# A change to a kernel

A Trainium2 kernel in Tile. Each change is traced through the code before it is run; then its result is given, and at the end why.

## The inputs

From the reference program:

~~~python
kernel_name = 'mk_conv_seq_d4_conv_nhwc256_015a15'
~~~

The reference program's inputs, by name, type and shape:

~~~text
x: float32 [4, 64, 256, 256]
L0_conv_z: float32 [1, 256, 33]
L0_conv_Xw1: float32 [33, 64]
L0_conv_Xb1: float32 [64]
L0_conv_Xw2: float32 [64, 64]
L0_conv_Xb2: float32 [64]
L0_conv_Xw3: float32 [64, 64]
L0_conv_Xb3: float32 [64]
L0_conv_Xwo: float32 [64, 64]
L0_conv_Xfreq: float32 [1, 64]
L0_conv_Yw1: float32 [33, 64]
L0_conv_Yb1: float32 [64]
L0_conv_Yw2: float32 [64, 64]
L0_conv_Yb2: float32 [64]
L0_conv_Yw3: float32 [64, 64]
L0_conv_Yb3: float32 [64]
L0_conv_Ywo: float32 [64, 64]
L0_conv_Yfreq: float32 [1, 64]
L0_conv_bias: float32 [64]
L1_conv_z: float32 [1, 256, 33]
L1_conv_Xw1: float32 [33, 64]
L1_conv_Xb1: float32 [64]
L1_conv_Xw2: float32 [64, 64]
L1_conv_Xb2: float32 [64]
L1_conv_Xw3: float32 [64, 64]
L1_conv_Xb3: float32 [64]
L1_conv_Xwo: float32 [64, 64]
L1_conv_Xfreq: float32 [1, 64]
L1_conv_Yw1: float32 [33, 64]
L1_conv_Yb1: float32 [64]
L1_conv_Yw2: float32 [64, 64]
L1_conv_Yb2: float32 [64]
L1_conv_Yw3: float32 [64, 64]
L1_conv_Yb3: float32 [64]
L1_conv_Ywo: float32 [64, 64]
L1_conv_Yfreq: float32 [1, 64]
L1_conv_bias: float32 [64]
L2_conv_v: float32 [2, 1, 1, 256, 256]
L2_conv_conv_w: float32 [2, 64, 64]
L2_conv_tau: float32 [2, 1, 1, 256, 256]
L3_conv_z: float32 [1, 256, 33]
L3_conv_Xw1: float32 [33, 64]
L3_conv_Xb1: float32 [64]
L3_conv_Xw2: float32 [64, 64]
L3_conv_Xb2: float32 [64]
L3_conv_Xw3: float32 [64, 64]
L3_conv_Xb3: float32 [64]
L3_conv_Xwo: float32 [64, 64]
L3_conv_Xfreq: float32 [1, 64]
L3_conv_Yw1: float32 [33, 64]
L3_conv_Yb1: float32 [64]
L3_conv_Yw2: float32 [64, 64]
L3_conv_Yb2: float32 [64]
L3_conv_Yw3: float32 [64, 64]
L3_conv_Yb3: float32 [64]
L3_conv_Ywo: float32 [64, 64]
L3_conv_Yfreq: float32 [1, 64]
L3_conv_bias: float32 [64]
~~~

## The kernel

This version passes the check below.

~~~python
import math
import numpy as np
import concourse.bass as bass
import concourse.tile as tile
from concourse import mybir
from concourse._compat import with_exitstack
F32 = mybir.dt.float32
F32R = mybir.dt.float32r
AF = mybir.ActivationFunctionType
ALU = mybir.AluOpType
PSUM = bass.MemoryType.PSUM
DRAM = bass.MemoryType.DRAM
B, C, S, EMB, ORD = 4, 64, 256, 33, 64
P = 128
ROW = S + P
GT = 4
BUFS = {"res": 1, "y": 3, "co": 2}
INV_2PI = float(np.float32(1.0 / (2.0 * math.pi)))
MAGIC = float(1.5 * 2.0**23)
C1 = 6.28125
C2 = 2028.0 / 2.0**20
C3 = float(np.float32(2.0 * math.pi - C1 - C2))
PI_IN = float(np.nextafter(np.float32(math.pi), np.float32(0)))
def ap(t, offset, dims):
    return bass.AP(tensor=t.tensor, offset=t.offset + offset, ap=dims)
@with_exitstack
def conv_seq_kernel(ctx, tc, x, fz, fw, bias, decay, haar, haar_row, factors, vt, taut, wmix, out):
    nc = tc.nc
    const = ctx.enter_context(tc.tile_pool(name="const", bufs=1))
    dram = ctx.enter_context(tc.tile_pool(name="dram", bufs=1, space=DRAM))
    zpool = ctx.enter_context(tc.tile_pool(name="zpool", bufs=1))
    tp = ctx.enter_context(tc.tile_pool(name="toep", bufs=5))
    io = ctx.enter_context(tc.tile_pool(name="io", bufs=2))
    mx = ctx.enter_context(tc.tile_pool(name="mx", bufs=2))
    psm = ctx.enter_context(tc.tile_pool(name="psm", bufs=4, space=PSUM))
    psx = ctx.enter_context(tc.tile_pool(name="psx", bufs=2, space=PSUM))
    hbt = const.tile([P, P], F32, name="hbt")
    hb = const.tile([P, P], F32R, name="hb")
    hbr = const.tile([P, P], F32R, name="hbr")
    hrow = const.tile([P, 2, P], F32, name="hrow")
    hsinv, ident = hrow[:, 0, :], hrow[:, 1, :]
    wb = const.tile([P, 2, P], F32, name="wb")
    bsb = const.tile([P, 3, C], F32, name="bsb")
    z = zpool.tile([P, 2, S, C], F32, name="z")
    sd = zpool.tile([P, 8, 2, 2, P], F32, name="sd")
    keep = [dram.tile([C, P, 2, 2, P], F32, name=f"keep{b}") for b in range(B)]
    coef = [dram.tile([2, C, P, S], F32, name=f"coef{b}") for b in range(B)]
    scales = dram.tile([S // 4 // GT, P, 2, GT, 16], F32, name="scales")
    pads = [dram.tile([C, 2, ROW], F32, name=f"pad{layer}") for layer in range(3)]
    late = dram.tile([B, C, P, 2, S], F32, name="late")
    room = z.rearrange("p h r c -> p (h r c)")
    free = [0]
    def part(n, parts=P):
        free[0] += n
        return room[:parts, free[0] - n : free[0]]
    dsb = part(S + 1)
    def filters(layer, queue):
        fz_sb, fw_sb = part(S + P, EMB), part(3 * P + 4)
        par = 3 * P
        st = {}
        def load():
            nc.sync.dma_start(fz_sb, fz[layer])
            queue.dma_start(fw_sb, fw[layer])
        def begin(n):
            ps = bank(f"fp{layer}_{n}").rearrange("p m s -> p (m s)")[:, :S]
            if n == 0:
                nc.tensor.matmul(ps, fz_sb[:, S:], fz_sb[:, :S], start=True, stop=True)
            else:
                nc.tensor.matmul(ps, fw_sb[:, (n - 1) * P : n * P], st["h"], start=True, stop=True)
            u, k = st["u"], st["k"] = part(S), part(S)
            nc.vector.tensor_scalar(
                u, ps, fw_sb[:, par + n : par + n + 1], fw_sb[:, par + 3 : par + 4], ALU.add, ALU.mult
            )
            nc.vector.tensor_scalar(k, u, INV_2PI, MAGIC, ALU.mult, ALU.add)
            nc.vector.tensor_scalar(k, k, -MAGIC, None, ALU.add)
        def finish(n):
            u, k, h = st["u"], st["k"], part(S)
            for c in (C1, C2, C3):
                nc.vector.scalar_tensor_tensor(u, k, -c, u, ALU.mult, ALU.add)
            nc.vector.tensor_scalar(u, u, PI_IN, -PI_IN, ALU.min, ALU.max)
            nc.scalar.activation(h, u, AF.Sin)
            st["h"] = h
        def end():
            ps = bank(f"fo{layer}").rearrange("p m s -> p (m s)")[:, :S]
            nc.tensor.matmul(ps, fw_sb[:, 2 * P : 3 * P], st["h"], start=True, stop=True)
            f = part(ROW)
            nc.vector.memset(f[:, S:], 0.0)
            nc.vector.scalar_tensor_tensor(f[:, :S], ps, dsb[:, S:], dsb[:, :S], ALU.mult, ALU.mult)
            for axis, queue in enumerate((nc.scalar, nc.sync)):
                queue.dma_start(pads[layer][:, axis, :], f[axis * C : (axis + 1) * C])
            st["f"] = f
        def warm(n):
            ps = psx.tile([P, 2, S], F32, name=f"warm{layer}", tag="mix")
            for i in range(n):
                nc.tensor.matmul(ps[:, i % 2, :], st["f"][:, :P], st["f"][:, :S], start=True, stop=True)
        steps = [(lambda n=n, do=do: do(n)) for n in range(3) for do in (begin, finish)]
        return [load, *steps, end, warm]
    def constants():
        signs = part(P)
        nc.sync.dma_start(hbt, haar[0])
        nc.sync.dma_start(signs, haar[1])
        nc.sync.dma_start(hrow, haar_row)
        nc.vector.memset(wb, 0.0)
        for r in range(2):
            nc.sync.dma_start(wb[r * C : (r + 1) * C, r, :], wmix)
        nc.scalar.copy(hb, signs)
        nc.scalar.copy(hbr, hbt)
    def tables():
        free[0] = S + 1
        vts, fac = (part(2 * 16 * S // 4).rearrange("p (i g k) -> p i g k", i=2, k=16) for _ in range(2))
        def load():
            nc.sync.dma_start(vts[:, 0], vt)
            nc.sync.dma_start(vts[:, 1], taut)
            nc.sync.dma_start(fac, factors)
        def scale(i):
            nc.vector.tensor_mul(vts[:, i], vts[:, i], fac[:, i])
            nc.sync.dma_start(
                scales[:, :, i].rearrange("n p g j -> p n (g j)"), vts[:, i].rearrange("p (n g) j -> p n (g j)", g=GT)
            )
        return [load, lambda: scale(0), lambda: scale(1)]
    def toeplitz(layer, c, name):
        t = tp.tile([P, 2, S], F32, name=name, tag="toep")
        nc.sync.dma_start(t, ap(pads[layer], c * 2 * ROW, [[1, P], [ROW, 2], [1, S]]))
        return t
    def bank(name):
        return psm.tile([P, 2, S], F32, name=name, tag="mm")
    def contract(ps, src, t):
        for m in range(2):
            nc.tensor.matmul(ps[:, m, :], src[:, 0, m * P : (m + 1) * P], t[:, ::-1], start=True, stop=False)
            nc.tensor.matmul(ps[:, m, P:], src[:, 1, m * P : (m + 1) * P], t[:, : P - 1 : -1], start=False, stop=True)
    def first(b, st, key, layer, new):
        def run(c):
            s = st[c]
            ps = bank(f"p{new}_{b}_{c}")
            contract(ps, s[key], s[layer][:, 0, :])
            a = io.tile([P, 2, S], F32, name=f"{new}_{b}_{c}", tag="mid")
            nc.scalar.copy(a, ps)
            s[new] = a
        return run
    def second(b, st, key, layer, res, new, tag, ahead=None):
        def run(c):
            s = st[c]
            if ahead is not None:
                s[ahead] = toeplitz(ahead, c, f"t{ahead}_{b}_{c}")
            ps = bank(f"p{new}_{b}_{c}")
            contract(ps, s[key], s[layer][:, 1, :])
            y = io.tile([P, 2, S], F32, name=f"{new}_{b}_{c}", tag=tag, bufs=BUFS[tag])
            nc.vector.scalar_tensor_tensor(y, s[res], bsb[:, layer, c : c + 1], ps, ALU.mult, ALU.add)
            s[new] = y
        return run
    def butterfly(b):
        d = mx.tile([P, 2, C], F32, name=f"bfly_{b}", tag="mag")
        nc.vector.tensor_sub(d, z[:, :, 0, :], z[:, :, 1, :])
        nc.vector.tensor_add(z[:, :, 0, :], z[:, :, 0, :], z[:, :, 1, :])
        nc.vector.tensor_copy(z[:, :, 1, :], d)
    events = []
    def at(tick, place, run, unit):
        events.append((tick, place, len(events), run, unit))
    def stream(stages, ticks):
        for unit, tick in enumerate(ticks):
            for s, stage in enumerate(stages):
                if stage is not None:
                    at(tick + s, -s, stage, unit)
    def convolutions(b, ticks, in_parts=(), border=None):
        st = {}
        def after(tick, n):
            return tick if border is None or tick < border or n < C // 4 - 2 else border + 3 * (tick - border)
        def load(c):
            xt = io.tile([P, 2, S], F32, name=f"x_{b}_{c}", tag="in", bufs=3)
            nc.sync.dma_start(xt, x[b, c].rearrange("(k p) w -> p k w", p=P))
            st[c] = {"x": xt, 0: toeplitz(0, c, f"t0_{b}_{c}")}
        last_second = second(b, st, "a1", 1, "y0", "y1", "res")
        def pairs(c):
            last_second(c)
            v = st.pop(c)["y1"].rearrange("p k (w e) -> p k w e", e=2)
            t = sd[:, c % 8]
            nc.vector.tensor_add(t[:, :, 0, :], v[:, :, :, 0], v[:, :, :, 1])
            nc.vector.tensor_sub(t[:, :, 1, :], v[:, :, :, 0], v[:, :, :, 1])
            nc.scalar.dma_start(keep[b][c], t)
        def levels(steps):
            def run(n):
                t = sd[:, n % 2 * 4 : n % 2 * 4 + 4]
                for step in steps:
                    v = t[:, :, :, 0, :].rearrange("p c k (w e) -> p (c k) w e", e=2 * step)
                    even, odd = v[:, :, :, 0], v[:, :, :, step]
                    nc.vector.tensor_sub(odd, even, odd)
                    nc.vector.scalar_tensor_tensor(even, even, 2.0, odd, ALU.mult, ALU.subtract)
            return run
        parts = {}
        def split(c):
            w = parts[c] = mx.tile([P, 2, 2, S], F32R, name=f"sp_{b}_{c}", tag="sp", bufs=1)
            t = sd[:, c % 8].rearrange("p k e w -> p k (e w)")
            nc.scalar.copy(w[:, 0], t)
            nc.vector.tensor_tensor(w[:, 1], t, w[:, 0].bitcast(F32), ALU.subtract)
        def down(c):
            ps = bank(f"pz_{b}_{c}")
            flat = "p k w -> p (k w)"
            if c in in_parts:
                for i in range(2):
                    nc.tensor.matmul(
                        ps.rearrange(flat), hbr, parts[c][:, i].rearrange(flat), start=(i == 0), stop=(i == 1)
                    )
            else:
                nc.tensor.matmul(
                    ps.rearrange(flat), hbt, sd[:, c % 8].rearrange("p k e w -> p (k e w)"), start=True, stop=True
                )
            t = io.tile([P, 2, S], F32, name=f"co_{b}_{c}", tag="co", bufs=BUFS["co"])
            nc.scalar.copy(t, ps)
            nc.sync.dma_start(coef[b][:, c].rearrange("k p w -> p k w"), t)
        stream(
            [load, first(b, st, "x", 0, "a0"), second(b, st, "a0", 0, "x", "y0", "y", ahead=1), first(b, st, "y0", 1, "a1"), pairs],
            ticks,
        )
        for n in range(C // 4):
            end = ticks[4 * n + 3] + 4
            for s, steps in enumerate([(1,), (2, 4), (8, 16, 32, 64)]):
                at(after(end + 1 + s, n), 1, levels(steps), n)
            for j in range(4):
                if 4 * n + j in in_parts:
                    at(after(end + 3 + j, n), 2, split, 4 * n + j)
                at(after(end + 4 + j, n), 2, down, 4 * n + j)
        return after(ticks[-1] + 11, C // 4 - 1)
    def mixing(b, start, n_act):
        st = {}
        def load(g):
            f = mx.tile([P, 2, S], F32, name=f"f_{b}_{g}", tag="f", bufs=3)
            nc.sync.dma_start(f, coef[b].rearrange("k c p w -> (k c) p w")[:, 2 * g : 2 * g + 2])
            st[g] = {"f": f}
            if g % GT == 0:
                t = mx.tile([P, 2, GT, 16], F32, name=f"vt_{b}_{g}", tag="vt")
                nc.sync.dma_start(t, scales[g // GT])
                st["vt", g // GT] = t
        def scale(g, i):
            return st["vt", g // GT][:, i, g % GT, :]
        def over(g, i, n):
            return scale(g, i)[:, :n].unsqueeze(2).to_broadcast([P, n, C])
        def mix(g):
            f = st[g]["f"]
            ps = psx.tile([P, 2, 2, S], F32, name=f"px_{b}_{g}", tag="mix")
            for q in range(2):
                for h in range(2):
                    nc.tensor.matmul(
                        ps[:, h, q, :],
                        f[:, q, h * P : (h + 1) * P],
                        wb.rearrange("p r n -> p (r n)"),
                        start=True,
                        stop=True,
                    )
            if g == 0:
                one, two = ps[:, :, 0, :P], ps[:, :, 0, P:]
                d = mx.tile([P, 2, P], F32, name=f"d_{b}", tag="mag")
                nc.vector.tensor_copy(d, two)
                nc.vector.tensor_sub(two, one, d)
                nc.vector.tensor_add(one, one, d)
            f4 = mx.tile([P, 16, C], F32, name=f"f4_{b}_{g}", tag="f4")
            px = ps.rearrange("p h q (r i o) -> p (h q r i) o", r=2, i=2)
            n = 16 - n_act
            nc.vector.tensor_tensor(f4[:, :n], px[:, :n], over(g, 0, n), ALU.mult)
            for j in range(n, 16):
                nc.scalar.mul(f4[:, j], px[:, j], scale(g, 0)[:, j : j + 1])
            st[g]["f4"] = f4
        def shrink(g):
            f4 = st[g]["f4"]
            mag = mx.tile([P, 16, C], F32, name=f"mag_{b}_{g}", tag="mag")
            nc.scalar.activation(mag, f4, AF.Abs)
            nc.scalar.activation(f4, f4, AF.Sign)
            nc.vector.tensor_sub(mag, mag, over(g, 1, 16))
            st[g]["mag"] = mag
        def signed(g):
            mag = st[g]["mag"]
            nc.vector.scalar_tensor_tensor(mag, mag, 0.0, st[g]["f4"], ALU.max, ALU.mult)
        def add(g):
            parts = st.pop(g)["mag"].rearrange("p (h r i) o -> p h r i o", h=2, i=2)
            nc.vector.tensor_add(z[:, :, 4 * g : 4 * g + 4, :], parts[:, :, :, 0, :], parts[:, :, :, 1, :])
        for g in range(S // 4):
            at(start + g - 2, 0, load, g)
            for s, stage in enumerate([mix, shrink, signed, add]):
                at(start + g + s, -1 - s, stage, g)
    def inverse(b, start, put_off):
        st = {}
        def fetch(c):
            if c == 0:
                butterfly(b)
            r = mx.tile([P, 2, 2, P], F32, name=f"r_{b}_{c}", tag="f", bufs=3)
            nc.sync.dma_start(r, keep[b][c])
            a = mx.tile([P, 2, 2, P], F32, name=f"zc_{b}_{c}", tag="mag")
            nc.scalar.copy(a, z[:, :, :, c].rearrange("p h (i k) -> p h k i", k=2))
            st[c] = {"r": r, "z": a}
        def rows(c):
            a = st[c]["z"]
            ps = psm.tile([P, 2, 2, P], F32, name=f"pw_{b}_{c}", tag="mm")
            for m in range(2):
                nc.tensor.matmul(ps[:, m, 0, :], a[:, 0, m, :], hsinv, start=True, stop=True)
                nc.tensor.transpose(ps[:, m, 1, :], a[:, 1, m, :], ident)
            w = mx.tile([P, 2, 2, 2, P], F32R, name=f"w_{b}_{c}", tag="f4")
            nc.scalar.copy(w[:, 0], ps)
            nc.vector.tensor_tensor(w[:, 1], ps, w[:, 0].bitcast(F32), ALU.subtract)
            st[c]["w"] = w
            if c not in put_off:
                st[c][2] = toeplitz(2, c, f"t2_{b}_{c}")
        def cols(c):
            ps = psm.tile([P, 2, 2, P], F32, name=f"pu_{b}_{c}", tag="mm")
            flat = "p m e w -> p (m e w)"
            for i in range(2):
                nc.tensor.matmul(
                    ps.rearrange(flat), hb, st[c]["w"][:, i].rearrange(flat), start=(i == 0), stop=(i == 1)
                )
            t = io.tile([P, 2, 2, P], F32, name=f"t_{b}_{c}", tag="res", bufs=BUFS["res"])
            nc.vector.scalar_tensor_tensor(t, st[c]["r"], 0.5, ps, ALU.mult, ALU.add)
            u = io.tile([P, 2, S], F32, name=f"u_{b}_{c}", tag="y", bufs=BUFS["y"])
            v = u.rearrange("p m (w e) -> p m w e", e=2)
            nc.vector.tensor_add(v[:, :, :, 0], t[:, :, 0, :], t[:, :, 1, :])
            nc.vector.tensor_sub(v[:, :, :, 1], t[:, :, 0, :], t[:, :, 1, :])
            st[c]["u"] = u
        ends = last(b, st, nc.scalar)
        for c in range(C):
            at(start + c, -1, fetch, c)
            at(start + c + 1, -9, rows, c)
            at(start + c + 2, -8, cols, c)
            if c in put_off:
                at(start + c + 3, -5, lambda c: nc.scalar.dma_start(late[b, c], st.pop(c)["u"]), c)
            else:
                for s, stage in enumerate(ends):
                    at(start + c + 3 + s, s - 7, stage, c)
    def last(b, st, queue):
        return [
            first(b, st, "u", 2, "a3"),
            second(b, st, "a3", 2, "u", "y3", "co"),
            lambda c: queue.dma_start(out[b, c].rearrange("(k p) w -> p k w", p=P), st.pop(c)["y3"]),
        ]
    def convolution(which, ticks):
        for (b, c), tick in zip(which, ticks):
            st = {}
            def load(c, b=b, st=st):
                u = io.tile([P, 2, S], F32, name=f"v_{b}_{c}", tag="in", bufs=3)
                nc.sync.dma_start(u, late[b, c])
                st[c] = {"u": u, 2: toeplitz(2, c, f"t2_{b}_{c}")}
            for s, stage in enumerate([load, *last(b, st, nc.sync)]):
                at(tick + s, -s, stage, c)
    def spread(begin, end, n=C):
        return [begin + i * (end - begin - 1) // (n - 1) for i in range(n)]
    put_off = [c for c in range(C) if c % 5 in (2, 4)]
    one, two, three = filters(0, nc.scalar), filters(1, nc.scalar), filters(2, nc.sync)
    one[0]()
    nc.sync.dma_start(dsb, decay)
    two[0]()
    nc.sync.dma_start(bsb, ap(bias, 0, [[0, P], [C, 3], [1, C]]))
    for do in (one[1], one[2], two[1], one[3], one[4], two[2], one[5], one[6], two[3], one[7], *two[4:7]):
        do()
    one[8](6)
    two[7]()
    two[8](9)
    for tick, do in enumerate([constants, None, None, *three[:-1], *tables()], 4):
        if do is not None:
            at(tick, 3, lambda unit, do=do: do(), 0)
    groups = S // 4
    ready = convolutions(0, range(C), in_parts=range(C))
    ahead = C
    start = ready + 3
    for b in range(B):
        mixing(b, start, 12 if b + 1 < B else 8)
        end = start + groups + 3
        if b + 1 < B:
            ready = convolutions(b + 1, spread(ahead, end + 2), in_parts=range(0, C, 2 if b == 0 else 1), border=end)
        else:
            convolution(
                [(i, c) for i in range(B - 1) for c in sorted(put_off)], spread(start - 2, end + 2, (B - 1) * len(put_off))
            )
        inverse(b, end, put_off if b + 1 < B else ())
        start = max(end + C, ready + 3)
        ahead = start - 3
    for _, _, _, stage, unit in sorted(events, key=lambda e: e[:3]):
        stage(unit)
def _haar_order():
    down = np.zeros((P, 2), np.int64)
    for q in range(2):
        down[0, q] = q
        n = 1
        while n < P:
            down[n : 2 * n, q] = 2 * n + q * n + np.arange(n)
            n *= 2
    local = np.zeros(P, np.int64)
    n = 1
    while n < P:
        length = P // n
        local[length // 2 :: length] = n + np.arange(n)
        n *= 2
    along = np.concatenate([local, P + np.arange(P)])
    return down.reshape(-1), along, local
def _haar_local():
    h = np.zeros((P, P))
    h[0] = 1.0 / 16.0
    n = 1
    while n < P:
        length = P // n
        for i in range(n):
            h[n + i, i * length : i * length + length // 2] = length**-0.5
            h[n + i, i * length + length // 2 : (i + 1) * length] = -(length**-0.5)
        n *= 2
    return h.astype(np.float32)
def _decay():
    t = np.linspace(0.0, 1.0, S)
    deltas = np.linspace(math.log(0.01) / 1.5, math.log(0.01) / 0.3, C)
    d = np.exp(-t[None, :] * np.abs(deltas)[:, None]).astype(np.float32)[:, ::-1]
    scale = np.repeat(np.array([1.0 / (2 * S), 1.0], np.float32), C)
    return np.concatenate([np.tile(d, (2, 1)), scale[:, None]], axis=1)
def kernel(**inputs):
    import concourse.bacc as _bacc
    from concourse.bass_utils import run_bass_kernel_spmd as _run
    g = {k: np.asarray(v) for k, v in inputs.items()}
    def lay(a):
        return np.ascontiguousarray(a)
    layers = ("L0", "L1", "L3")
    fz, fw = [], []
    for n in layers:
        fz.append(np.concatenate([g[f"{n}_conv_z"][0, ::-1].T, g[f"{n}_conv_Xw1"], g[f"{n}_conv_Yw1"]], axis=1))
        w = np.zeros((2, ORD, 3 * P + 4), np.float32)
        for i, a in enumerate("XY"):
            for k, name in enumerate(("w2", "w3", "wo")):
                w[i, :, k * P + i * ORD : k * P + (i + 1) * ORD] = g[f"{n}_conv_{a}{name}"]
            for k, name in enumerate(("b1", "b2", "b3", "freq")):
                w[i, :, 3 * P + k] = g[f"{n}_conv_{a}{name}"].reshape(ORD)
        fw.append(w.reshape(P, 3 * P + 4))
    down, along, level = _haar_order()
    def coefficients(a):
        a = a.reshape(2, S, S)[:, down][:, :, along]
        return lay(a.reshape(2, S // 4, 4, 2, P).transpose(4, 1, 3, 2, 0).reshape(P, S // 4, 16))
    local = _haar_local()
    half = (local * np.where(np.arange(P) == 0, math.sqrt(2.0), 1.0)[:, None]).astype(np.float32)
    scaled = (half * np.float32(math.sqrt(0.5)))[level]
    rows = np.repeat(np.abs(local).max(axis=1), 2).reshape(1, S // 4, 1, 4, 1)
    signs = np.sign(local)
    factors = np.stack(
        [
            (rows**power * np.stack([first, np.full(P, second)], axis=1).reshape(P, 1, 2, 1, 1) * np.ones((1, 2))).reshape(
                P, S // 4, 16
            )
            for power, first, second in ((2, np.abs(scaled).max(axis=1), 0.5), (1, np.ones(P), math.sqrt(0.5)))
        ],
        axis=1,
    ).astype(np.float32)
    arrays = {
        "x": lay(g["x"]),
        "fz": lay(np.stack(fz)),
        "fw": lay(np.stack(fw)),
        "bias": lay(np.stack([g[f"{n}_conv_bias"] for n in layers])),
        "decay": _decay(),
        "haar": lay(np.stack([signs.T, signs])),
        "haar_row": lay(np.stack([scaled, np.eye(P, dtype=np.float32)], axis=1)),
        "factors": lay(factors),
        "vt": coefficients(g["L2_conv_v"]),
        "taut": coefficients(g["L2_conv_tau"]),
        "wmix": lay(g["L2_conv_conv_w"].transpose(2, 0, 1).reshape(C, 2 * C)),
    }
    nc = _bacc.Bacc("TRN2", target_bir_lowering=False, num_devices=1)
    args = [
        nc.dram_tensor(f"in_{n}", a.shape, mybir.dt.from_np(a.dtype), kind="ExternalInput").ap()
        for n, a in arrays.items()
    ]
    args.append(nc.dram_tensor("out_y", (B, C, S, S), F32, kind="ExternalOutput").ap())
    with tile.TileContext(nc) as tc:
        conv_seq_kernel(tc, *args)
    r = _run(nc, [{f"in_{n}": a for n, a in arrays.items()}], core_ids=[0])
    return r.results[0]["out_y"]
~~~

## The check

Each version is built for the chip and then run in the instruction-level simulator with its race detector on. The run must end, and the outputs must be finite and agree with the reference within bounds. A version can fail by a data race, a semaphore race, a deadlock, NaN or inf, wrong values, a read of memory that it has not written, or a refusal by the build. The simulator fills memory that was never written with NaN and refuses most reads of bytes that still belong to an earlier tile. Tile gives a tile its slot at its first write; tiles of one tag take their slots in the order in which the code first writes them, while other ready work may be reordered; a deadlock over slots is found when the kernel is built.

## Change 1, to the kernel above

~~~diff
--- before.py
+++ after.py
@@ -14,6 +14,7 @@
 P = 128
 ROW = S + P
 GT = 4
+EARLY = 8
 BUFS = {"res": 1, "y": 3, "co": 2}
 INV_2PI = float(np.float32(1.0 / (2.0 * math.pi)))
 MAGIC = float(1.5 * 2.0**23)
@@ -34,7 +35,6 @@
     mx = ctx.enter_context(tc.tile_pool(name="mx", bufs=2))
     psm = ctx.enter_context(tc.tile_pool(name="psm", bufs=4, space=PSUM))
     psx = ctx.enter_context(tc.tile_pool(name="psx", bufs=2, space=PSUM))
-    hbt = const.tile([P, P], F32, name="hbt")
     hb = const.tile([P, P], F32R, name="hb")
     hbr = const.tile([P, P], F32R, name="hbr")
     hrow = const.tile([P, 2, P], F32, name="hrow")
@@ -96,7 +96,7 @@
         steps = [(lambda n=n, do=do: do(n)) for n in range(3) for do in (begin, finish)]
         return [load, *steps, end, warm]
     def constants():
-        signs = part(P)
+        signs, hbt = part(P), part(P)
         nc.sync.dma_start(hbt, haar[0])
         nc.sync.dma_start(signs, haar[1])
         nc.sync.dma_start(hrow, haar_row)
@@ -161,10 +161,14 @@
             for s, stage in enumerate(stages):
                 if stage is not None:
                     at(tick + s, -s, stage, unit)
-    def convolutions(b, ticks, in_parts=(), border=None):
+    def convolutions(b, ticks, borders=()):
         st = {}
         def after(tick, n):
-            return tick if border is None or tick < border or n < C // 4 - 2 else border + 3 * (tick - border)
+            for border in borders:
+                left = sum(t < border + 2 for t in ticks) // 4
+                if left - 2 <= n < left and tick >= border:
+                    return border + 3 * (tick - border)
+            return tick
         def load(c):
             xt = io.tile([P, 2, S], F32, name=f"x_{b}_{c}", tag="in", bufs=3)
             nc.sync.dma_start(xt, x[b, c].rearrange("(k p) w -> p k w", p=P))
@@ -195,15 +199,8 @@
         def down(c):
             ps = bank(f"pz_{b}_{c}")
             flat = "p k w -> p (k w)"
-            if c in in_parts:
-                for i in range(2):
-                    nc.tensor.matmul(
-                        ps.rearrange(flat), hbr, parts[c][:, i].rearrange(flat), start=(i == 0), stop=(i == 1)
-                    )
-            else:
-                nc.tensor.matmul(
-                    ps.rearrange(flat), hbt, sd[:, c % 8].rearrange("p k e w -> p (k e w)"), start=True, stop=True
-                )
+            for i in range(2):
+                nc.tensor.matmul(ps.rearrange(flat), hbr, parts[c][:, i].rearrange(flat), start=(i == 0), stop=(i == 1))
             t = io.tile([P, 2, S], F32, name=f"co_{b}_{c}", tag="co", bufs=BUFS["co"])
             nc.scalar.copy(t, ps)
             nc.sync.dma_start(coef[b][:, c].rearrange("k p w -> p k w"), t)
@@ -216,8 +213,7 @@
             for s, steps in enumerate([(1,), (2, 4), (8, 16, 32, 64)]):
                 at(after(end + 1 + s, n), 1, levels(steps), n)
             for j in range(4):
-                if 4 * n + j in in_parts:
-                    at(after(end + 3 + j, n), 2, split, 4 * n + j)
+                at(after(end + 3 + j, n), 2, split, 4 * n + j)
                 at(after(end + 4 + j, n), 2, down, 4 * n + j)
         return after(ticks[-1] + 11, C // 4 - 1)
     def mixing(b, start, n_act):
@@ -339,7 +335,8 @@
                 at(tick + s, -s, stage, c)
     def spread(begin, end, n=C):
         return [begin + i * (end - begin - 1) // (n - 1) for i in range(n)]
-    put_off = [c for c in range(C) if c % 5 in (2, 4)]
+    put_off = [[c for c in range(C) if c % 5 in (2, 4)]] * 2 + [range(2, C, 3), ()]
+    deferred = [(b, c) for b in range(B) for c in put_off[b]]
     one, two, three = filters(0, nc.scalar), filters(1, nc.scalar), filters(2, nc.sync)
     one[0]()
     nc.sync.dma_start(dsb, decay)
@@ -354,21 +351,32 @@
         if do is not None:
             at(tick, 3, lambda unit, do=do: do(), 0)
     groups = S // 4
-    ready = convolutions(0, range(C), in_parts=range(C))
-    ahead = C
-    start = ready + 3
+    ready = [convolutions(0, range(C))]
+    begin = C
+    start = ready[0] + 3
+    ends, ahead = [], []
     for b in range(B):
-        mixing(b, start, 12 if b + 1 < B else 8)
-        end = start + groups + 3
+        ends.append(start + groups + 3)
+        mixing(b, start, 12 if b + 1 < B else 7)
+        if b == 0:
+            ahead = spread(begin, ends[0] + 2)
+            ready.append(convolutions(1, ahead, borders=ends))
+        elif b == 1:
+            ahead = spread(begin, ends[1] + 2, C + EARLY)
+            ready.append(convolutions(2, ahead[:C], borders=ends))
+            ahead = ahead[C:]
+        elif b == 2:
+            more = spread(begin, ends[2] + 2, C - EARLY)
+            ready.append(convolutions(3, ahead + more, borders=ends[1:]))
+            free = sorted(set(range(begin, ends[2] + 2)) - set(more))
+            convolution(deferred[: len(free)], free)
+            deferred = deferred[len(free) :]
+        else:
+            convolution(deferred, spread(start - 2, ends[3] + 2, len(deferred)))
+        inverse(b, ends[b], put_off[b])
         if b + 1 < B:
-            ready = convolutions(b + 1, spread(ahead, end + 2), in_parts=range(0, C, 2 if b == 0 else 1), border=end)
-        else:
-            convolution(
-                [(i, c) for i in range(B - 1) for c in sorted(put_off)], spread(start - 2, end + 2, (B - 1) * len(put_off))
-            )
-        inverse(b, end, put_off if b + 1 < B else ())
-        start = max(end + C, ready + 3)
-        ahead = start - 3
+            start = max(ends[b] + C, ready[b + 1] + 3)
+            begin = start - 3
     for _, _, _, stage, unit in sorted(events, key=lambda e: e[:3]):
         stage(unit)
 def _haar_order():
~~~

### Trace

1. The diff, in order.
- `EARLY = 8`: a new constant, used to split ticks.
- `hbt` leaves the `const` pool and becomes `part(P)` inside `constants()`, so it lives in `room`, which aliases `z`.
- `convolutions` loses `in_parts`; `border` becomes a list `borders`, and `after` stretches the last two groups before each border.
- `down` always uses the two-matmul form with `hbr` and `parts[c]`; `split` runs for every c (tag "sp", bufs=1).
- `put_off` becomes a list per batch; `deferred` lists the (b, c) pairs.
- The driver loop changes: conv 1 alone, conv 2 on the first 64 of 72 ticks, conv 3 with 8 early ticks plus 56, and some deferred units placed in the unused ticks, held in a variable `free`. The buffer to watch is `sd` (8 slots, shared by all batches).

2. `hbt` removal. Its remaining reader is `nc.scalar.copy(hbr, hbt)` in `constants()`, after `nc.sync.dma_start(hbt, haar[0])`. `down` now reads `hbr`, F32R as before. The writer precedes the reader under the local name, so this closes, provided `part` returns sane ranges (step 6).

3. `sp` ring, one buffer. For one group, `split` of unit j is at `end+3+j` and `down` at `end+4+j`, both at place 2. `down` of j-1 was appended before `split` of j, so at a shared tick `down` comes first. The matmuls reading slot j-1 precede the new write; no slot deadlock. The hardware operands are F32R by F32R, an already used form.

4. Ticks by hand.
- Conv 0: ticks 0..63, `ready[0]` = 63+11 = 74; start = 77; `ends[0]` = 77+64+3 = 144.
- Conv 1: `spread(64, 146)` = 64 + i*81//63, last 145. All are below 146, so left = 16 and n = 14, 15 are stretched. `ready[1]` = 144 + 3*(156-144) = 180. Start = max(208, 183) = 208, begin = 205.
- b = 1: `ends[1]` = 208+67 = 275. `spread(205, 277, 72)` = 205 + i*71//71 = 205+i. Conv 2 takes 205..268; `ahead` keeps 269..276.
- Conv 2 borders are [144, 275]. For 144, left = 0, so no n matches. For 275, left = 64//4 = 16, so n = 14, 15 are stretched from tick 275. `ready[2]` = 275 + 3*(279-275) = 287. Start = 339, begin = 336, `ends[2]` = 406.
- Conv 3: ticks 269..276, then `spread(336, 408, 56)` = 336 + i*71//55.

5. Is each `sd` slot consumed by `split` before the next `pairs` writes it? `pairs(c)` writes `sd[:, c % 8]` at tick+4, place -4, and is never passed through `after`; `split` reads `sd[:, c % 8]` at place 2.
- First trip, conv 0: c=0 has split at 3+4+3 = 10; c=8 has pairs at 12. It closes.
- Middle, conv 2 group 14 (c=56..59): end = 264+4 = 268, splits at 271..274; conv 3 c=0..3 have pairs at 273..276. Each split is two ticks earlier. It closes.
- Conv 2 group 15 (c=60..63, slots 4..7): end = 268+4 = 272. The levels fall at 273, 274, 275. Splits at 275..278 are stretched to 275, 278, 281, 284. Conv 3 c=4..7 have load ticks 273..276, so pairs at 277, 278, 279, 280 into slots 4..7.
- Slot 4: split 275, pairs 277; safe. Slot 5: split(61) and pairs(5) are both at 278, but the sort puts place -4 before place 2, so pairs writes first. Slot 6: pairs at 279, split(62) at 281. Slot 7: pairs at 280, split(63) at 284.
So for c=61, 62, 63 the code overwrites the slot with batch 3's channels 5, 6, 7 before `split` copies it. Tile follows code order between the write and the read, so nothing races: `split` simply reads the newer data, and `down` stores it into `coef[2][:, 61..63]`. Batch 3's group 1 levels only come at 293, so these are also unlevelled values. They are finite and belong to the wrong image.

6. The name `free`. `conv_seq_kernel` has `free = [0]`, and `part` does `free[0] += n`. In the driver, same function scope, b = 2 executes `free = sorted(set(range(begin, ends[2] + 2)) - set(more))`. Is `part` still called after that? Yes: `constants` and the steps of `three` run in the final event loop. `more` holds 336, 337, 338, 339 and then 336 + 284//55 = 341, so `free[0]` is 340, in place of the 4353 that `tables()` left there.
- `signs` becomes 340..468 and `hbt` 468..596. The old contents, of filter one, were last used earlier in code order.
- `three`: n=0 takes u 596..852, k 852..1108, h 1108..1364. n=1 takes u 1364..1620, k 1620..1876, h 1876..2132. n=2 takes u 2132..2388, k 2388..2644.
- `fz_sb` and `fw_sb` of `three` were allotted at creation: one begins at 257, each takes 384+388 = 772, so three has `fz_sb` 1801..2185 and `fw_sb` 2185..2573.
- n=1 damages only `fz_sb`, already consumed in `begin(0)`. In n=2, the matmul reads `fw_sb[:, P:2*P]` first, and the first `tensor_scalar` reads its scalars at 2569..2573 while writing u up to 2388. Then k is written over 2388..2573, which covers the `wo` columns 2441..2569.
- `end()` does `nc.tensor.matmul(ps, fw_sb[:, 2 * P : 3 * P], st["h"], ...)`: it now reads rounded phase integers instead of `wo`. The filter of layer 2 is wrong, and `pads[2]` feeds the `toeplitz(2, ...)` of every output channel. The numbers stay finite.

7. Do tile dependencies make either overlap a race or a NaN? Both are same-tensor accesses in code order on tracked tiles, and the bytes were written each time: `sd` by `pairs`, `fw_sb` columns by k. So neither G nor B arises from them.

8. Remaining places. `deferred` holds 25+25+21 = 71 pairs; 16 go to the free ticks and 55 into b = 3. The first 16 are batch 0, whose `late` writes begin after tick 144, before 336. Tag rings: deferred and conv 3 loads use disjoint ticks, so at most one "in" unit enters per tick with three buffers; "mid" has a0 and a1 live at once, two buffers; "toep" peaks within five. No deadlock appears. SBUF shrinks by `hbt`.

9. Weighing. Two independent faults, both fixed by code order and present on every schedule: layer 2's output weights are overwritten through the rebound `free`, and three channels of batch 2's coefficients come from batch 3. Neither breaks the build, stalls or yields NaN. The forecast is a complete run with finite, plainly wrong outputs.

Verdict before the run: it gives wrong values (chance of passing: 3 in 100).

### Result

The version deadlocked.

~~~text
DeadlockException: Deadlock detected!
Tile vt_2_8_18074 (needed by I-18075, InstDMACopy from kernel.py::227) is waiting for a slot of tag 'vt' of pool 'mx' (bufs=2); all of that tag's slots are held by vt_2_0_17538, vt_2_4_17824.
Tile x_3_10_17590 (needed by I-17591, InstDMACopy from kernel.py::174) is waiting for a slot of tag 'in' of pool 'io' (bufs=3); all of that tag's slots are held by x_3_7_15445, x_3_8_17495, x_3_9_17540.
Tile u_1_1_15517 (needed by I-15518, InstTensorTensor from kernel.py::308) is waiting for a slot of tag 'y' of pool 'io' (bufs=3); all of that tag's slots are held by u_1_0_15464, y0_3_5_15432, y0_3_6_15491.
Tile r_1_5_15654 (needed by I-15655, InstDMACopy from kernel.py::281) is waiting for a slot of tag 'f' of pool 'mx' (bufs=3); all of that tag's slots are held by r_1_2_15493, r_1_3_15553, r_1_4_15615.
Tile y1_3_5_15532 (needed by I-15533, InstTensorScalarPtr from kernel.py::148) is waiting for a slot of tag 'res' of pool 'io' (bufs=1); all of that tag's slots are held by t_1_1_15515.
Tile t2_1_5_15666 (needed by I-15667, InstDMACopy from kernel.py::123) is waiting for a slot of tag 'toep' of pool 'toep' (bufs=5); all of that tag's slots are held by t1_3_6_15484, t1_3_7_15544, t2_1_0_15406, t2_1_1_15457, t2_1_3_15574.
Tile zc_1_6_15686 (needed by I-15687, InstTensorCopy from kernel.py::283) is waiting for a slot of tag 'mag' of pool 'mx' (bufs=2); all of that tag's slots are held by zc_1_4_15617, zc_1_5_15656.
If the tiles on a line above must be live at the same time, raise bufs= for their tag or give some of them another tag.
  line 469, in kernel: with tile.TileContext(nc) as tc:
~~~

## Trying a fix

With `EARLY = 8`, 72 units fill ticks 205 to 276 without a gap. At tick 278, place -8, `t_1_1` holds the only `res` slot and needs `u_1_1`. The `y` slots hold `u_1_0`, `y0_3_5` and `y0_3_6`. `y0_3_5` ends with `y1_3_5`, which waits for `res`. The passing kernel left tick 275 empty. A repair needs that gap; another `y` buffer costs 2048 bytes, where about 1280 appear left. `EARLY = 4` restores ticks 268 to 274 and 276. The slips of steps 5 and 6 need mending too: stretched group 14 would split slots 2 and 3 after the new `pairs`, and `free` must not be rebound.

~~~diff
--- before.py
+++ after.py
@@ -15,5 +15,5 @@
 ROW = S + P
 GT = 4
-EARLY = 8
+EARLY = 4
 BUFS = {"res": 1, "y": 3, "co": 2}
 INV_2PI = float(np.float32(1.0 / (2.0 * math.pi)))
@@ -167,5 +167,5 @@
             for border in borders:
                 left = sum(t < border + 2 for t in ticks) // 4
-                if left - 2 <= n < left and tick >= border:
+                if left - 1 <= n < left and tick >= border:
                     return border + 3 * (tick - border)
             return tick
@@ -369,7 +369,7 @@
             more = spread(begin, ends[2] + 2, C - EARLY)
             ready.append(convolutions(3, ahead + more, borders=ends[1:]))
-            free = sorted(set(range(begin, ends[2] + 2)) - set(more))
-            convolution(deferred[: len(free)], free)
-            deferred = deferred[len(free) :]
+            gaps = sorted(set(range(begin, ends[2] + 2)) - set(more))
+            convolution(deferred[: len(gaps)], gaps)
+            deferred = deferred[len(gaps) :]
         else:
             convolution(deferred, spread(start - 2, ends[3] + 2, len(deferred)))
~~~

Tick 275 is empty again, so `y0_3_2` ends before `u_1_1` is needed. Group 14 of batch 2 splits at 274 to 277, before `pairs` at 276, 277, 278 and 280; group 15 keeps slots 4 to 7 untouched until 340. `part` keeps its counter at 4353. The main risk is the border at 406, where a deferred unit takes the gap: it uses no `y` or `res` slot but does use `toep`, where a sixth tile must wait for `pairs`. Chance of passing: 70 in 100.

The patched version passed the check.

The run confirms the patch as a whole; no hunk was tested alone, and it was not run on a chip. It cures the fault, giving up four early channels and one group's stretch per border. "`y0_3_2` ends before `u_1_1` is needed" is false: its last read is at 278, place -4; the slot of `y0_3_1`, last read at 277, place -4, is the free one. "A repair needs that gap" is too strong: the run shows a repair that has the gap, and does not exclude others. Tick 406 stays worth watching.

## Why change 1 failed

A ring over slots closes when no holder of the tag can be released without the waiter. A holder is stuck in this way when its last reader must first write a tile whose own slot is released only through the waiter, as `y0_3_5` is here through `y1_3_5`, `t_1_1` and `u_1_1`. The rule, slots in code order, is the check's; the ring of `y` and `res` is read from its message and the code. Before the change, 64 ticks over the same span ended 273, 274, 276, and that gap kept a `y` slot free.

On a chip. The build stops while the instructions are being ordered, so no program exists and nothing reaches a chip.

The trace in hindsight. Step 8 failed. It says "No deadlock appears" after looking at "in", "mid" and "toep" only. `BUFS = {"res": 1, "y": 3, "co": 2}` was printed, and `cols` and `second`/`pairs` share "y" and "res". Step 4 had already found 205+i, one unit on every tick through 276, with `ends[1]` = 275; running ticks 276 to 278 by place would have shown three live "y" tiles before `u_1_1`. Its claim that "toep" peaks within five is false too: at tick 277, place -9, `t2_1_1` is a sixth beside `t0_3_7`, `t0_3_6`, `t1_3_5`, `t1_3_4` and `t2_1_0`. That alone is a wait for `pairs` of channel 4 and closes no ring. Step 9's forecast of a complete run falls with it.

Steps 5 and 6 describe two further faults, which never ran because the build stopped first. The patched version has neither. It uses `gaps` instead of rebinding `free`. With `EARLY = 4` the early channels take only slots 0 to 3, so the slots 5 to 7 that step 5 found overwritten are left alone, and `left - 1` leaves group 14 unstretched, so its splits stay ahead of the new `pairs`.

To carry over. When a schedule change puts units on ticks that were empty beside another stage sharing pool tags, run each shared tag, above all one with a single buffer, through the overlapping ticks in place order, and where a tile must wait, ask whether at least one holder can be released without it.
